# A change to a kernel

A Trainium2 kernel in raw Bass. Each change is traced through the code before it is run; then its result is given, and at the end why.

## The inputs

The reference program's inputs, by name, type and shape:

~~~text
L0_attn_x: float32 [8, 256, 128]
L0_attn_W_in: float32 [256, 128]
L0_attn_W_conv: float32 [128, 1, 4]
L0_attn_b_conv: float32 [128]
L0_attn_W_xproj: float32 [32, 128]
L0_attn_W_dt: float32 [128, 128]
L0_attn_b_dt: float32 [128]
L0_attn_A_log: float32 [128, 16]
L0_attn_ln_gamma: float32 [128]
L0_attn_ln_beta: float32 [128]
L0_attn_W_out: float32 [128, 128]
L0_attn_b_out: float32 [128]
L0_ffn_gate_w: float32 [8, 128]
L0_ffn_gate_up_w: float32 [8, 1024, 128]
L0_ffn_down_w: float32 [8, 128, 512]
~~~

## The kernel

This version passes the check below. Parts that the changes do not touch are left out, as marked.

~~~python
from contextlib import ExitStack
import concourse.bass as bass
from concourse import mybir
ALU = mybir.AluOpType
ACT = mybir.ActivationFunctionType
AX = mybir.AxisListType
F32 = mybir.dt.float32
F32R = mybir.dt.float32r
BF16 = mybir.dt.bfloat16
I32 = mybir.dt.int32
I16 = mybir.dt.int16
U32 = mybir.dt.uint32
P = 128
B, L, D = 8, 256, 128
T = B * L
C = T // P
GROUPS, GC = 4, C // 4
GT = GC * P
E, F, TOPK = 8, 512, 2
FC = F // P
J = TOPK * C
NT = (T * TOPK - E) // P + E
RING = 6
UNROLL = 6
HEAD, TAIL = 7, 2
LOOPS = (NT - TAIL - HEAD) // UNROLL
TURN_AHEAD, TURN_H_AFTER, DOWN_AFTER = 2, 1, 2
assert TURN_AHEAD <= TAIL and DOWN_AFTER <= HEAD
PUT_AFTER = RING + TURN_AHEAD + DOWN_AFTER
PER_SLOT = tuple(len(range(r, NT, RING)) for r in range(RING))
HALVES = slice(0, F // 2), slice(F // 2, F)
GATE_AND_UP = slice(0, F), slice(F, 2 * F)
GU = 2 * F
WCOLS = GU + FC * D
N = 16
TAPS = 4
PAD = TAPS
BLEN = L + PAD
EPS = 1e-5
BC_PARTS = 3
BCR = BC_PARTS * 2 * N
IN_BANK, Z_BANK, DECAY_BANK = 2, 4, 4
DT_BANK, BC_BANK = (6, 6, 6, 0), (7, 7, 7, 1)
Y_AFTER = 3
Y_BANK = (0, 1, 7, 6)
TURN_BANK = (0, 0, 0)
LGT_BANK = 7
LOGITS_BANK = (2, 2, 4, 4)
EARLY_EXPERTS = 5
PE_EXPERTS = 4
FIRST_ON_ACT = 3
START_BANK = 7
ACT_GROUPS = 2
DVE_DELTAS = 3
X_BANK, GATE_BANK, UP_BANK, HT_BANK, RESULT_BANK = 0, (1, 3), (2, 6), 7, (4, 5)
SETUP_BANK = 3, 1, 7
SPLIT_BANK = 5, 6
SPARE_BANK = 1
B_LAG, C_LAG = 5, 4
K_IOTA, K_TRI, K_CENTRE, K_IDENT = 0, P, 2 * P, 3 * P
K_TILE = 4 * P
K_BLOCK = K_TILE + NT
K_P = K_BLOCK + J
K_SEL = K_P + 1
K_COLS = K_SEL + 2 * N
V_BCONV, V_BDT, V_GAMMA, V_BETA, V_CONV = 0, 1, 2, 3, 4
V_ALOG = V_CONV + TAPS
V_COLS = V_ALOG + N
M_INX, M_INZ, M_DT, M_OUT, M_BOUT, M_BC = 0, D, 2 * D, 3 * D, 4 * D, 5 * D
M_GATE = M_BC + BCR
M_COLS = M_GATE + E
assert GU == 2 * FC * D
assert HEAD + LOOPS * UNROLL == NT - TAIL and UNROLL % RING == 0 and UNROLL % 6 == 0
def past(value):
    return not isinstance(value, int) or value > 0
def tile_steps(engine, step):
    for i in range(HEAD):
        step(i, i % UNROLL, lambda k: (i + k) // RING)
    with engine.Fori(0, LOOPS) as m:
        for u in range(UNROLL):
            step(m * UNROLL + (HEAD + u), (HEAD + u) % UNROLL,
                 lambda k: m * (UNROLL // RING) + (HEAD + u + k) // RING)
    for i in range(NT - TAIL, NT):
        step(i, i % UNROLL, lambda k: (i + k) // RING)
def within(t):
    return not isinstance(t, int) or t < NT
def macaron_block(nc, x_in, experts_in, consts_in, vectors_in, mats_in, out):
    with ExitStack() as ctx:
        def sb(name, shape, dt=F32):
            return ctx.enter_context(nc.sbuf_tensor(name, shape, dt))
        def sem(name):
            return ctx.enter_context(nc.semaphore(name))
        xn_dram = [nc.dram_tensor(f"xn_rows_{l}", (T, D), F32).ap() for l in range(2)]
        y_dram = [nc.dram_tensor(f"expert_rows_{l}", (TOPK * T, D), F32).ap() for l in range(2)]
        ps = ctx.enter_context(nc.psum_tensor("ps", [P, 8, 512], F32))
        consts = sb("consts", [P, K_COLS])
        vectors = sb("vectors", [P, V_COLS])
        mats = sb("mats", [P, M_COLS])
        ident = consts[:, K_IDENT:K_IDENT + P]
        tri_b = sb("tri_b", [P, P], BF16)
        ones_b = sb("ones_b", [P, P], BF16)
# ... lines 102 to 142 left out
        slot = sb("slot", [P, C, E])
# ... lines 144 to 146 left out
        JP = J // GROUPS
        iota_x = sb("iota_x", [P, P, JP], BF16)
        tile_x = sb("tile_x", [P, NT, JP], BF16)
        block_b = sb("block_b", [P, J], BF16)
        at_row, at_tile = 0, GROUPS * JP * P // 2
        at_ids = at_tile + J * NT // 2
        in_row = shared[:, at_row:at_tile].bitcast(BF16).rearrange("p (a r j) -> p a r j", a=GROUPS, j=JP)
        in_tile = shared[:, at_tile:at_ids].bitcast(BF16).rearrange("p (g t j) -> p g t j", g=GROUPS, t=NT)
        ids_rhs = shared[:, at_ids:at_ids + J * NT].bitcast(BF16).rearrange(
            "p (v g t j) -> p v g t j", v=2, g=GROUPS, t=NT)
        put_f = sb("put_f", [P, NT])
        put_i = sb("put_i", [P, NT], I32)
        get_i = sb("get_i", [P, NT], I32)
        le_end = sb("le_end", [P, NT, E])
        exp_f = sb("exp_f", [P, NT])
        weights_i = sb("weights_i", [P, NT], I32)
        xg = sb("xg", [P, RING, D])
        xT_hi = sb("xT_hi", [P, 3, P], F32R)
        xT_lo = sb("xT_lo", [P, 3, P], F32R)
        hidden = sb("hidden", [P, 4, F])
        gelu, hact = hidden[:, 0:2], hidden[:, 2:4]
        hT = sb("hT", [P, 3, F])
        ysb = sb("ysb", [P, RING, D])
        ids = sb("ids", [P, NT])
        gate = sb("gate", [P, T])
        ybuf = [rows.rearrange("p (k c d) -> p k c d", k=TOPK, c=GC) for rows in
                [ring_space[:, i * TOPK * GT:(i + 1) * TOPK * GT] for i in range(3)] + [gate[:, 0:TOPK * GT]]]
        delta = xn[:].rearrange("p c d -> p (c d)")
        hc = shared[:, 0:4 * GT].rearrange("p (r t) -> p r t", r=4)
        silu = shared[:, 4 * GT:6 * GT].rearrange("p (r t) -> p r t", r=2)
        soft = shared[:, 0:4 * GT]
        c_row = shared[:, 4 * GT:8 * GT].rearrange("p (r t) -> p r t", r=4)
        bc = sb("bc", [P, T], BF16)
        bc_rest = hidden[0:2 * 2 * N, 2, :]
        rings = ring_space[:, 0:6 * GT].rearrange("p (r t) -> p r t", r=6)
        lgT = shared[0:E, 4 * GT:6 * GT].rearrange("p (r t) -> p r t", r=2)
        out_scaled = shared[:, 0:4 * GT].rearrange("p (q t) -> p q t", q=GROUPS)
        bx, hs = [rings[:, 0], rings[:, 1], gelu[:, 0], gelu[:, 1]], rings[:, 2:6]
        consts_in_s, vectors_in_s, mats_in_s = sem("consts_loaded"), sem("vectors_loaded"), sem("mats_loaded")
        x_loaded = [sem(f"x_loaded_{g}") for g in range(GROUPS)]
# ... lines 187 to 203 left out
        index_ready = sem("index_ready")
        gathered = [sem(f"gathered_{r}") for r in range(RING)]
        scattered = [sem(f"scattered_{r}") for r in range(RING)]
        x_turned, xT_hi_done, xT_ready = sem("x_turned"), sem("xT_hi_done"), sem("xT_ready")
        gate_done, gelu_done = sem("gate_done"), sem("gelu_done")
        up_done, hact_done = sem("up_done"), sem("hact_done")
        h_turned, hT_ready = sem("h_turned"), sem("hT_ready")
        down_done, y_ready = sem("down_done"), sem("y_ready")
        y_loaded = [sem(f"y_loaded_{g}") for g in range(GROUPS)]
        y_scaled = [sem("y_scaled_by_act"), sem("y_scaled_by_pool")]
        x_moved = sem("x_moved")
        xz_done, silu_done, gate_ready = sem("xz_done"), sem("silu_done"), sem("gate_ready")
        proj_done, abs_done, exp_done, log_done = sem("proj_done"), sem("abs_done"), sem("exp_done"), sem("log_done")
        pos_done = sem("pos_done")
        dg_ready, bc_hi_done, bc_rest_done, bc_mid_done, bc_ready = (
            sem("dg_ready"), sem("bc_hi_done"), sem("bc_rest_done"), sem("bc_mid_done"), sem("bc_ready"))
        cb_added, decay_padded, delta_ready = sem("cb_added"), sem("decay_padded"), sem("delta_ready")
        pool_delta_ready, pool_dg_ready = sem("pool_delta_ready"), sem("pool_dg_ready")
        b_spread, c_spread, c_copied, decay_ready = sem("b_spread"), sem("c_spread"), sem("c_copied"), sem("decay_ready")
        bx_ready, h_ready, hc_ready, hc_summed = sem("bx_ready"), sem("h_ready"), sem("hc_ready"), sem("hc_summed")
        yT_ready, y_turned, out_done, out_added = sem("yT_ready"), sem("y_turned"), sem("out_done"), sem("out_added")
        out_scaled_s = sem("out_scaled")
        yvar_ready, yrstd_ready = sem("yvar_ready"), sem("yrstd_ready")
        stored = sem("stored")
        def spread(ap, axis, shape):
            return ap.unsqueeze(axis).to_broadcast(shape)
        def batch_pair(q):
            return xnT[:, 2 * q:2 * q + 2, PAD:BLEN]
        def y_bank(q):
            if isinstance(q, int):
                return ps[:, 7 - q % 2, :]
            return ps[:, bass.ds(q + 5, 1), :].rearrange("p o t -> p (o t)")
        def grp(g):
            return slice(g * GC, (g + 1) * GC)
        def wait_normalised(engine, s, g):
            if s == 0 and g >= FIRST_ON_ACT:
                engine.wait_ge(xn_last_ready, g - FIRST_ON_ACT + 1)
            elif s == 2 and g >= ACT_GROUPS:
                engine.wait_ge(xn_last_ready, GROUPS - FIRST_ON_ACT + g - ACT_GROUPS + 1)
            else:
                engine.wait_ge(xn_ready, (0, FIRST_ON_ACT, FIRST_ON_ACT + GROUPS)[s] + g + 1)
        block = ctx.enter_context(nc.Block())
        @block.sync
        def _(sp):
# ... lines 248 to 254 left out
            for l in range(2):
# ... lines 256 to 260 left out
                if l == 0:
# ... lines 262 to 264 left out
                    sp.dma_start(vectors[:], vectors_in).then_inc(vectors_in_s, 16)
                for r in range(RING):
                    sp.wait_ge(scattered[r], 16 * (l + 1) * PER_SLOT[r])
                for g in range(GROUPS):
# ... lines 269 to 275 left out
        def _(pool):
            order = [0]
            def chain(ins):
                order[0] += 1
                ins.then_inc(pool_order, 1)
                pool.wait_ge(pool_order, order[0])
# ... lines 282 to 286 left out
            def rsqrt(s, g):
                v = grp(g)
                pool.wait_ge(var_ready, s * GROUPS + g + 1)
                pool.tensor_tensor(rstd[:, v], var_e[:, v], neg_half[:, v], ALU.pow).then_inc(rstd_ready, 1)
            def rsqrt_y(g):
                v = grp(g)
                pool.wait_ge(yvar_ready, g + 1)
                pool.tensor_tensor(yrstd[:, v], var_y[:, v], neg_half[:, v], ALU.pow).then_inc(yrstd_ready, 1)
            def ffn(l):
                t0 = l * NT
                def get(t):
                    r = t % RING
                    if t >= RING:
                        pool.wait_ge(x_turned, t0 + t - RING + 1)
                    pool.indirect_dma_start(
                        out=xg[:, r, :], out_offset=None, in_=xn_dram[l],
                        in_offset=bass.IndirectOffsetOnAxis(ap=get_i[:, t:t + 1].bitcast(U32), axis=0),
                        bounds_check=T - 1, oob_is_err=False).then_inc(gathered[r], 16)
                def put(t):
                    pool.wait_ge(y_ready, t0 + t + 1)
                    pool.indirect_dma_start(
                        out=y_dram[l], in_=ysb[:, t % RING, :], in_offset=None,
                        out_offset=bass.IndirectOffsetOnAxis(ap=put_i[:, t:t + 1].bitcast(U32), axis=0),
                        bounds_check=TOPK * T - 1, oob_is_err=False).then_inc(scattered[t % RING], 16)
                pool.wait_ge(index_ready, l + 1)
                for g in range(GROUPS):
                    pool.wait_ge(xn_stored[g], 16 * (l + 1))
                for t in range(RING):
                    get(t)
                for t in range(RING, NT + PUT_AFTER):
                    if t < NT:
                        get(t)
                    if t >= PUT_AFTER:
                        put(t - PUT_AFTER)
            def scale_experts(l, g):
                pool.wait_ge(y_loaded[g], 16 * TOPK * (l + 1))
                pool.tensor_tensor(ybuf[g][:, 1], ybuf[g][:, 1],
                                   spread(half_w[:, 1, grp(g)], 2, [P, GC, D]), ALU.mult).then_inc(y_scaled[1], 1)
            def mamba():
                scale_experts(0, 0)
                scale_experts(0, 1)
                rsqrt(1, 0)
                scale_experts(0, 2)
                rsqrt(1, 1)
                scale_experts(0, 3)
                rsqrt(1, 2)
                rsqrt(1, 3)
                pool.wait_ge(setup_copied, 3)
                pool.wait_ge(xn_ready, FIRST_ON_ACT + GROUPS)
                pool.tensor_tensor(x[:], x[:], spread(out_c[:], 1, [P, C, D]), ALU.add).then_inc(cb_added, 1)
                pool.wait_ge(cb_added, 1)
                for q in range(DVE_DELTAS, GROUPS):
                    cols = slice(q * GT, (q + 1) * GT)
                    pool.wait_ge(log_done, q + 1)
                    pool.wait_ge(pos_done, q + 1)
                    pool.tensor_tensor(delta[:, cols], delta[:, cols], soft[:, cols], ALU.add
                                       ).then_inc(pool_delta_ready, 1)
                    pool.wait_ge(pool_delta_ready, q - DVE_DELTAS + 1)
                    pool.tensor_tensor(gate[:, cols], gate[:, cols], delta[:, cols], ALU.mult).then_inc(pool_dg_ready, 1)
                    pool.wait_ge(pool_dg_ready, q - DVE_DELTAS + 1)
                def step(k, n, ring_new):
                    pool.wait_ge(h_ready, k + 1)
                    pool.wait_ge(c_copied, k + 1)
                    if not ring_new:
                        pool.wait_ge(hc_summed, k - 3)
                    pool.tensor_tensor(hc[:, n % 4, :], hs[:, n % 4, :], c_row[:, n % 4, :],
                                       ALU.mult).then_inc(hc_ready, 1)
                for n in range(N):
                    step(n, n, n < 4)
                with pool.Fori(1, GROUPS) as q:
                    for n in range(N):
                        step(q * N + n, n, False)
            pool.wait_ge(consts_in_s, 16)
            pool.tensor_scalar(minus_ident[:], ident, -1.0, None, ALU.mult).then_inc(minus_ident_ready, 1)
            for g in range(GROUPS):
                rsqrt(0, g)
# ... lines 363 to 372 left out
        def _(act):
            def copy_turned(s, g):
                act.wait_ge(xn_turned, s * GROUPS + g + 1)
                nc.scalar.copy(batch_pair(g), ps[:, TURN_BANK[s] + g % 2, :].rearrange("p (b t) -> p b t", b=2)
                               ).then_inc(xnT_ready, 1)
            order = [0]
            def normalise(s, g):
                act.wait_ge(shift_ready, (FIRST_ON_ACT if s else 0) + g + 1)
                if s:
                    act.wait_ge(xn_stored[g], 16)
                for c in range(g * GC, (g + 1) * GC):
                    i = nc.scalar.activation(xn[:, c, :], x[:, c, :], ACT.Identity, bias=shift[:, c:c + 1],
                                             scale=rstd[:, c:c + 1])
                i.then_inc(xn_ready, 1)
            def copy_logits(g):
                act.wait_ge(lgT_ready, g + 1)
                if g >= 2:
                    act.wait_ge(logits_ready, GROUPS + g - 1)
                nc.scalar.copy(lgT[:, g % 2, :], ps[0:E, LGT_BANK, :]).then_inc(lgT_copied, 1)
            def scale_output(q):
                act.wait_ge(yrstd_ready, q + 1)
                act.wait_ge(out_done, q + 1)
                for c in range(GC):
                    i = nc.scalar.activation(out_scaled[:, q, c * P:(c + 1) * P], ps[:, 2 + q, c * P:(c + 1) * P],
                                             ACT.Copy, scale=yrstd[:, q * GC + c:q * GC + c + 1])
                i.then_inc(out_scaled_s, 1)
            def scale_experts(l, g):
                act.wait_ge(y_loaded[g], 16 * TOPK * (l + 1))
                for c in range(GC):
                    i = nc.scalar.activation(ybuf[g][:, 0, c, :], ybuf[g][:, 0, c, :], ACT.Copy,
                                             scale=half_w[:, 0, g * GC + c:g * GC + c + 1])
                i.then_inc(y_scaled[0], 1)
            def load_table(function, i):
                nc.scalar.activation(table_use[:, i:i + 1], consts[:, 0:1], function)
            def row_ids(l):
                act.wait_ge(in_tile_ready, l + 1)
                nc.scalar.activation(ids_rhs[:, 1], in_tile[:], ACT.Copy, scale=consts[:, K_P:K_P + 1]).then_inc(rows_ready, 1)
            def second_weight(l):
                act.wait_ge(ldiff_ready, l + 1)
                nc.scalar.activation(e2[:], ldiff[:], ACT.Exp).then_inc(e2_ready, 1)
            def ffn(l):
                t0 = l * NT
                def x_hi(t, slot):
                    act.wait_ge(x_turned, t0 + t + 1)
                    if past(t0 + t - 2):
                        act.wait_ge(up_done, t0 + t - 2)
                    nc.scalar.copy(xT_hi[:, slot % 3, :], ps[:, X_BANK, 0:P]).then_inc(xT_hi_done, 1)
                def act_gelu(t, slot):
                    act.wait_ge(gate_done, t0 + t + 1)
                    if past(t0 + t - 1):
                        act.wait_ge(hact_done, 2 * (t0 + t - 1))
                    for half in HALVES:
                        nc.scalar.activation(gelu[:, slot % 2, half], ps[:, GATE_BANK[slot % 2], half], ACT.Gelu
                                             ).then_inc(gelu_done, 1)
                def hT_copy(t, slot):
                    act.wait_ge(h_turned, t0 + t + 1)
                    if past(t0 + t - 2):
                        act.wait_ge(down_done, t0 + t - 2)
                    nc.scalar.copy(hT[:, slot % 3, :], ps[:, HT_BANK, :]).then_inc(hT_ready, 1)
                def step(i, slot, rounds):
                    act_gelu(i, slot)
                    if past(i - TURN_H_AFTER + 1):
                        hT_copy(i - TURN_H_AFTER, slot - TURN_H_AFTER)
                    if within(i + TURN_AHEAD):
                        x_hi(i + TURN_AHEAD, slot + TURN_AHEAD)
                for t in range(TURN_AHEAD):
                    x_hi(t, t)
                tile_steps(act, step)
                for t in range(NT - TURN_H_AFTER, NT):
                    hT_copy(t, t % UNROLL)
            def mamba():
                def input_silu(q):
                    act.wait_ge(xz_done, q + 1)
                    if q >= 2:
                        act.wait_ge(gate_ready, q - 1)
                    nc.scalar.activation(silu[:, q % 2, :], ps[:, IN_BANK + q % 2, :], ACT.Silu,
                                         bias=vectors[:, V_BCONV:V_BCONV + 1]).then_inc(silu_done, 1)
                def split_bc(q):
                    cols = slice(q * GT, (q + 1) * GT)
                    act.wait_ge(proj_done, q + 1)
                    if q < GROUPS - 1:
                        nc.scalar.copy(bc[0:BCR, cols], ps[0:BCR, BC_BANK[q], :]).then_inc(bc_hi_done, 1)
                    nc.scalar.activation(soft[:, cols], ps[:, DT_BANK[q], :], ACT.Abs,
                                         bias=vectors[:, V_BDT:V_BDT + 1]).then_inc(abs_done, 1)
                    if q < GROUPS - 1:
                        act.wait_ge(bc_rest_done, q + 1)
                        nc.scalar.copy(bc[0:2 * 2 * N, cols], bc_rest).then_inc(bc_mid_done, 1)
                def exp_minus(cols, groups):
                    act.wait_ge(abs_done, groups)
                    nc.scalar.activation(soft[:, cols], soft[:, cols], ACT.Exp, scale=-1.0).then_inc(exp_done, 1)
                load_table(ACT.Silu, 0)
                act.wait_ge(setup_mm, 1)
                nc.scalar.copy(conv_w[:].rearrange("p a b -> p (a b)"), ps[:, SETUP_BANK[0], :]).then_inc(setup_copied, 1)
                act.wait_ge(setup_mm, 2)
                nc.scalar.copy(out_w[:], ps[:, SETUP_BANK[1], 0:P]).then_inc(setup_copied, 1)
                for g in range(3):
                    scale_experts(0, g)
# ... lines 470 to 487 left out
                def decay(q, n):
                    from_delta = delta[:, bass.ds(q * GT, GT)].rearrange("p (b t) -> p b t", b=2)[:, :, 1:L]
                    to = ps[:, DECAY_BANK + n % 2, :].rearrange("p (b t) -> p b t", b=2)[:, :, 1:L]
                    nc.scalar.activation(to, from_delta, ACT.Exp, scale=neg_a[:, n:n + 1]).then_inc(decay_ready, 1)
                def copy_c(k, n, first, ring_new):
                    act.wait_ge(c_spread, k + 1)
                    if not ring_new:
                        act.wait_ge(hc_ready, k - 3)
                    if not first:
                        act.wait_ge(h_ready, k)
                    nc.scalar.copy(c_row[:, n % 4, :], ps[:, 2 + n % 2, :]).then_inc(c_copied, 1)
                act.wait_ge(decay_padded, 1)
                act.wait_ge(delta_ready, 1)
# ... lines 501 to 507 left out
                with act.Fori(1, GROUPS - 1) as q:
                    for n in range(N):
                        copy_c(q * N + n, n, False, False)
                        decay(q + (n + 1) // N, (n + 1) % N)
                for n in range(N):
                    copy_c((GROUPS - 1) * N + n, n, False, False)
                    if n + 1 < N:
                        decay(GROUPS - 1, n + 1)
            def hi_part(e):
                act.wait_ge(w_loaded[e], 16)
                nc.scalar.copy(w_hi[:, e, :], w_lo[:, e, :].bitcast(F32)).then_inc(w_hi_done, 1)
            def lo_part(e):
                for i, half in enumerate(GATE_AND_UP):
                    act.wait_ge(w_rest_made, 2 * e + i + 1)
                    nc.scalar.copy(w_lo[:, e, half], ps[:, SPLIT_BANK[i], :]).then_inc(w_lo_done, 1)
            for g in range(GROUPS):
                if g < FIRST_ON_ACT:
# ... lines 525 to 566 left out
        def _(pe):
            def keep_clock(n, bank=SPARE_BANK):
                for _ in range(n):
                    pe.matmul(ps[:, bank, :], ones_b[:], spread(ones_b[:], 1, [P, F // P, P]), start=True, stop=True)
            def turn_group(s, g):
                wait_normalised(pe, s, g)
                if g >= 2:
                    pe.wait_ge(xnT_ready, s * GROUPS + g - 1)
                for c in range(GC):
                    t = pe.transpose(ps[:, TURN_BANK[s] + g % 2, c * P:(c + 1) * P], xn[:, g * GC + c, :], ident)
                t.then_inc(xn_turned, 1)
            flat_hi, flat_lo, flat_down = (w[:].rearrange("p e w -> p (e w)") for w in (w_hi, w_lo, w_down))
            def split_weights(e):
                pe.wait_ge(w_hi_done, e + 1)
                if e == 0:
                    pe.wait_ge(minus_ident_ready, 1)
                for i, half in enumerate(GATE_AND_UP):
                    if e:
                        pe.wait_ge(w_lo_done, 2 * (e - 1) + i + 1)
                    pe.matmul(ps[:, SPLIT_BANK[i], :], ident, w_lo[:, e, half].bitcast(F32), start=True, stop=False)
                    pe.matmul(ps[:, SPLIT_BANK[i], :], minus_ident[:], w_hi[:, e, half],
                              start=False, stop=True).then_inc(w_rest_made, 1)
            def logits(g):
                pe.wait_ge(xnT_ready, g + 1)
                for c in range(GC):
                    at = 2 * g + c // 2, PAD + (c % 2) * P
                    m = pe.matmul(ps[:, LOGITS_BANK[g], (g * GC + c) * E:(g * GC + c + 1) * E],
                                  xnT[:, at[0], at[1]:at[1] + P], mats[:, M_GATE:M_GATE + E],
                                  start=True, stop=True)
                m.then_inc(logits_ready, 1)
            def logits_turned(g):
                pe.wait_ge(xnT_ready, 2 * GROUPS + g + 1)
                if g:
                    pe.wait_ge(lgT_copied, g)
                pe.matmul(ps[0:E, LGT_BANK, :], mats[:, M_GATE:M_GATE + E], batch_pair(g),
                          start=True, stop=True).then_inc(lgT_ready, 1)
            def logits_back(g):
                pe.wait_ge(lgT_copied, g + 1)
                for c in range(GC):
                    m = pe.transpose(ps[:, LOGITS_BANK[g], (g * GC + c) * E:(g * GC + c + 1) * E],
                                     lgT[:, g % 2, c * P:(c + 1) * P], ident[0:E, 0:E])
                m.then_inc(logits_ready, 1)
            def prefix(l):
                pe.wait_ge(picked_ready, l + 1)
                flat = picked[:].rearrange("p c e -> p (c e)")
                w = (C + 1) * E
                pe.matmul(ps[:, 3, 0:w], tri_b[:], flat, start=True, stop=False)
                for s in range(1, C + 1):
                    m = pe.matmul(ps[:, 3, s * E:w], ones_b[:], flat[:, 0:w - s * E], start=False, stop=(s == C))
                m.then_inc(prefix_ready, 1)
            def onehot(l):
                pe.wait_ge(rows_ready, l + 1)
                for g in range(GROUPS):
                    pe.wait_ge(onehot_ready, l * GROUPS + g + 1)
                    for i in range(JP):
                        j = g * JP + i
                        m = pe.matmul(ps[:, 4, 0:2 * NT], in_row[:, g, :, i],
                                      ids_rhs[:, :, g, :, i], start=(j == 0), stop=(j == J - 1))
                    m.then_inc(onehot_used, 1)
            def setup():
                pe.wait_ge(consts_ready, 1)
                for k in range(TAPS):
                    m = pe.transpose(ps[:, SETUP_BANK[0], k * P:(k + 1) * P], conv_rows[:, k, :], ident)
                m.then_inc(setup_mm, 1)
                pe.matmul(ps[:, SETUP_BANK[1], 0:P], consts[:, K_CENTRE:K_CENTRE + P], out_g[:],
                          start=True, stop=True).then_inc(setup_mm, 1)
                pe.matmul(ps[:, SETUP_BANK[2], 0:P], beta_b[:], mats[:, M_OUT:M_OUT + D],
                          start=True, stop=True).then_inc(setup_mm, 1)
            def ffn(l):
                t0 = l * NT
                def turn_x(t, slot, n):
                    r = slot % RING
                    pe.wait_ge(gathered[r], (l * PER_SLOT[r] + n + 1) * 16)
                    if past(t0 + t):
                        pe.wait_ge(xT_ready, t0 + t)
                    pe.transpose(ps[:, X_BANK, 0:P], xg[:, r, :], ident).then_inc(x_turned, 1)
                def split_product(acc, slot, expert, first):
                    hi, lo = (w[:, bass.ds(expert + first, F)] for w in (flat_hi, flat_lo))
                    pe.matmul(acc, xT_hi[:, slot % 3, :], hi, start=True, stop=False)
                    pe.matmul(acc, xT_hi[:, slot % 3, :], lo, start=False, stop=False)
                    return pe.matmul(acc, xT_lo[:, slot % 3, :], hi, start=False, stop=True)
                def gate_up(t, slot):
                    expert = weights_at(slot, GU)
                    pe.wait_ge(xT_ready, t0 + t + 1)
                    if past(t0 + t - 1):
                        pe.wait_ge(gelu_done, 2 * (t0 + t - 1))
                    split_product(ps[:, GATE_BANK[slot % 2], :], slot, expert, 0).then_inc(gate_done, 1)
                    if past(t0 + t - 1):
                        pe.wait_ge(hact_done, 2 * (t0 + t - 1))
                    split_product(ps[:, UP_BANK[slot % 2], :], slot, expert, F).then_inc(up_done, 1)
                def turn_h(t, slot):
                    if past(t0 + t):
                        pe.wait_ge(hT_ready, t0 + t)
                    for f in range(FC):
                        if f % 2 == 0:
                            pe.wait_ge(hact_done, 2 * (t0 + t) + f // 2 + 1)
                        m = pe.transpose(ps[:, HT_BANK, f * P:(f + 1) * P], hact[:, slot % 2, f * P:(f + 1) * P], ident)
                    m.then_inc(h_turned, 1)
                def down(t, slot):
                    expert = weights_at(slot, FC * D)
                    pe.wait_ge(hT_ready, t0 + t + 1)
                    if past(t0 + t - 1):
                        pe.wait_ge(y_ready, t0 + t - 1)
                    for f in range(FC):
                        m = pe.matmul(ps[:, RESULT_BANK[slot % 2], 0:D], hT[:, slot % 3, f * P:(f + 1) * P],
                                      flat_down[:, bass.ds(expert + f * D, D)], start=(f == 0), stop=(f == FC - 1))
                    m.then_inc(down_done, 1)
                def read_expert(t, slot):
                    pe.reg_load(weights_reg[slot % UNROLL], weights_i[0:1, bass.ds(t, 1)])
                def weights_at(slot, width):
                    return pe.snap(weights_reg[slot % UNROLL], min_val=0, max_val=E - 1) * width
                if l:
                    keep_clock(6)
                pe.wait_ge(index_ready, l + 1)
                if l:
                    keep_clock(10)
                read_expert(0, 0)
                for t in range(TURN_AHEAD):
                    turn_x(t, t, 0)
                pe.wait_ge(w_lo_done, 2 * PE_EXPERTS)
                pe.wait_ge(w_lo_by_dve, E - PE_EXPERTS)
                pe.wait_ge(down_loaded, 16)
                def step(i, slot, rounds):
                    if within(i + 1):
                        read_expert(i + 1, slot + 1)
                    gate_up(i, slot)
                    if past(i - TURN_H_AFTER + 1):
                        turn_h(i - TURN_H_AFTER, slot - TURN_H_AFTER)
                    if within(i + TURN_AHEAD):
                        turn_x(i + TURN_AHEAD, slot + TURN_AHEAD, rounds(TURN_AHEAD))
                    if past(i - DOWN_AFTER + 1):
                        down(i - DOWN_AFTER, slot - DOWN_AFTER)
                tile_steps(pe, step)
                for t in range(NT - TURN_H_AFTER, NT):
                    turn_h(t, t % UNROLL)
                for t in range(NT - DOWN_AFTER, NT):
                    down(t, t % UNROLL)
            def mamba():
                def through_w_in(q):
                    if q >= 2:
                        pe.wait_ge(gate_ready, q - 1)
                    pe.wait_ge(xnT_ready, GROUPS + q + 1)
                    for k in range(TAPS):
                        start = PAD - TAPS + 1 + k
                        pe.matmul(ps[:, IN_BANK + q % 2, :], conv_w[:, k, :], xnT[:, 2 * q:2 * q + 2, start:start + L],
                                  start=(k == 0), stop=(k == TAPS - 1))
                    pe.matmul(ps[:, Z_BANK + q % 2, :], mats[:, M_INZ:M_INZ + D], batch_pair(q),
                              start=True, stop=True).then_inc(xz_done, 1)
                def through_w_dt(q):
                    cols = slice(q * GT, (q + 1) * GT)
                    pe.wait_ge(gate_ready, q + 1)
                    if 0 < q < GROUPS - 1:
                        pe.wait_ge(abs_done, q)
                        pe.wait_ge(pos_done, q)
                    pe.matmul(ps[0:BCR, BC_BANK[q], :], mats[:, M_BC:M_BC + BCR], gate[:, cols], start=True, stop=True)
                    pe.matmul(ps[:, DT_BANK[q], :], mats[:, M_DT:M_DT + D], gate[:, cols],
                              start=True, stop=True).then_inc(proj_done, 1)
                setup()
                pe.wait_ge(x_moved, 1)
                pe.wait_ge(setup_copied, 3)
                keep_clock(9)
                for j in range(GROUPS + 2):
# ... lines 729 to 732 left out
                    if j >= 2:
                        through_w_dt(j - 2)
                def spread_b(q, n, first=False):
                    if not first:
                        pe.wait_ge(bx_ready, q * N + n - 1)
                    pe.matmul(ps[:, n % 2, :], sel_b[0:BCR, n:n + 1].to_broadcast([BCR, P]),
                              bc[0:BCR, bass.ds(q * GT, GT)], start=True, stop=True).then_inc(b_spread, 1)
                def spread_c(q, n, first=False):
                    if not first:
                        pe.wait_ge(c_copied, q * N + n - 1)
                    pe.matmul(ps[:, 2 + n % 2, :], sel_b[0:BCR, N + n:N + n + 1].to_broadcast([BCR, P]),
                              bc[0:BCR, bass.ds(q * GT, GT)], start=True, stop=True).then_inc(c_spread, 1)
                def spread_ahead(q, n):
                    spread_b(q + (n + B_LAG) // N, (n + B_LAG) % N)
                    spread_c(q + (n + C_LAG) // N, (n + C_LAG) % N)
                def sum_states(q, n, first):
                    k = q * N + n
                    pe.wait_ge(hc_ready, k + 1)
                    if n == 0 and not first:
                        pe.wait_ge(h_ready, (q - 1) * N + Y_AFTER + 2)
                    pe.matmul(y_bank(q), ident, hc[:, n % 4, :], start=(n == 0), stop=(n == N - 1)
                              ).then_inc(hc_summed, 1)
                pe.wait_ge(bc_ready, GROUPS)
# ... lines 756 to 759 left out
                for n in range(N):
                    sum_states(0, n, True)
                    spread_ahead(0, n)
                with pe.Fori(1, GROUPS - 1) as q:
                    for n in range(N):
                        sum_states(q, n, False)
                        spread_ahead(q, n)
                def y_rows(q):
                    pe.wait_ge(yT_ready, q + 1)
                    for c in range(GC):
                        m = pe.transpose(ps[:, Y_BANK[q], c * P:(c + 1) * P], y_chunk(q, c), ident)
                    m.then_inc(y_turned, 1)
                def through_w_out(q):
                    for c in range(GC):
                        m = pe.matmul(ps[:, 2 + q, c * P:(c + 1) * P], y_chunk(q, c), out_w[:], start=True, stop=True)
                    m.then_inc(out_done, 1)
                def y_chunk(q, c):
                    return xnT[:, 2 * q + c // 2, PAD + (c % 2) * P:PAD + (c % 2 + 1) * P]
                for n in range(N):
                    if n == N - 1:
# ... lines 780 to 784 left out
                        through_w_out(1)
                    sum_states(GROUPS - 1, n, False)
                    if n + B_LAG < N:
                        spread_b(GROUPS - 1, n + B_LAG)
# ... lines 789 to 796 left out
                for j in range(GROUPS + 2):
# ... lines 798 to 801 left out
                    if j >= 2:
                        logits_back(j - 2)
            weights_reg = [pe.alloc_register(f"weights_{r}") for r in range(UNROLL)]
            pe.wait_ge(xnT_padded, 1)
            keep_clock(24, START_BANK)
# ... lines 807 to 825 left out
        def _(dve):
            order = [0]
            def chain(ins):
                order[0] += 1
                ins.then_inc(dve_order, 1)
                dve.wait_ge(dve_order, order[0])
            def statistics(rows, g, ready_sem, var=var_e):
                for c in range(GC):
                    i = dve.bn_stats(stats[:, g * GC + c, :], rows(c))
                chain(i)
                for c in range(GC):
                    i = dve.bn_aggr(mv[:, g * GC + c, :], stats[:, g * GC + c, :])
                chain(i)
                dve.tensor_scalar(var[:, grp(g)], mv[:, grp(g), 1], EPS, None, ALU.add).then_inc(ready_sem, 1)
            def input_statistics(g):
                statistics(lambda c: x[:, g * GC + c, :], g, var_ready)
            def normalise(s, g):
                dve.wait_ge(rstd_ready, s * GROUPS + g + 1)
                if s:
                    dve.wait_ge(xn_stored[g], 16)
                for c in range(g * GC, (g + 1) * GC):
                    i = dve.tensor_scalar(xn[:, c, :], x[:, c, :], mv[:, c, 0:1], rstd[:, c:c + 1],
                                          ALU.subtract, ALU.mult)
                i.then_inc(xn_ready if s == 1 else xn_last_ready, 1)
            def mean_shift(s, g):
                dve.wait_ge(rstd_ready, s * GROUPS + g + 1)
                dve.scalar_tensor_tensor(out=shift[:, grp(g)], in0=mv[:, grp(g), 0], scalar=-1.0, in1=rstd[:, grp(g)],
                                         op0=ALU.mult, op1=ALU.mult).then_inc(shift_ready, 1)
            def route(l):
# ... lines 855 to 885 left out
                chain(dve.tensor_tensor(prod[:], top[:], spread(slot[:], 1, [P, TOPK, C, E]), ALU.mult))
                with nc.allow_low_precision(reason="one term of the sum is not 0, and it is a whole number"):
                    chain(dve.tensor_reduce(slot_i[:].rearrange("p (k c) -> p k c", k=TOPK), prod[:], AX.X, ALU.add))
                dve.tensor_scalar(slot_row[:], slot_i[:], P - 1, None, ALU.bitwise_and)
                chain(dve.tensor_scalar(slot_tile[:], slot_i[:], -P, None, ALU.bitwise_and))
                def blocks(ap, n):
                    return spread(ap.rearrange("p (g j) -> p g j", j=JP), 2, [P, GROUPS, n, JP])
                dve.tensor_tensor(in_tile[:], spread(tile_x[:], 1, [P, GROUPS, NT, JP]), blocks(slot_tile[:], NT),
                                  ALU.is_equal).then_inc(in_tile_ready, 1)
# ... lines 895 to 908 left out
            def second_weights(l):
                dve.wait_ge(e2_ready, l + 1)
                chain(dve.tensor_scalar(den[:], e2[:], 1.0, None, ALU.add))
                chain(dve.reciprocal(den[:], den[:]))
                dve.tensor_scalar(half_w[:, 0], den[:], 0.5, None, ALU.mult)
                chain(dve.tensor_tensor(half_w[:, 1], den[:], e2[:], ALU.mult))
                dve.tensor_scalar(half_w[:, 1], half_w[:, 1], 0.5, None, ALU.mult)
            def lo_part(e):
                dve.wait_ge(w_hi_done, e + 1)
                dve.tensor_tensor(w_lo[:, e, :], w_lo[:, e, :].bitcast(F32), w_hi[:, e, :].bitcast(F32),
                                  ALU.subtract).then_inc(w_lo_by_dve, 1)
            def setup():
                dve.wait_ge(mats_in_s, 16)
                dve.wait_ge(vectors_in_s, 16)
                for k in range(TAPS):
                    dve.tensor_scalar(conv_rows[:, k, :], mats[:, M_INX:M_INX + D], vectors[:, V_CONV + k:V_CONV + k + 1],
                                      None, ALU.mult)
                dve.tensor_scalar(out_g[:], mats[:, M_OUT:M_OUT + D], vectors[:, V_GAMMA:V_GAMMA + 1], None, ALU.mult)
                dve.tensor_copy(beta_b[:], vectors[:, V_BETA:V_BETA + 1].to_broadcast([P, P])).then_inc(consts_ready, 1)
                dve.wait_ge(setup_mm, 3)
                dve.tensor_tensor(out_c[:], ps[:, SETUP_BANK[2], 0:P], mats[:, M_BOUT:M_BOUT + D], ALU.add
                                  ).then_inc(setup_copied, 1)
            def ffn(l):
                t0 = l * NT
                def x_lo(t, slot):
                    dve.wait_ge(xT_hi_done, t0 + t + 1)
                    if past(t0 + t - 2):
                        dve.wait_ge(up_done, t0 + t - 2)
                    dve.tensor_tensor(xT_lo[:, slot % 3, :], ps[:, X_BANK, 0:P], xT_hi[:, slot % 3, :].bitcast(F32),
                                      ALU.subtract).then_inc(xT_ready, 1)
                def h_act(t, slot):
                    dve.wait_ge(up_done, t0 + t + 1)
                    if past(t0 + t - 1):
                        dve.wait_ge(h_turned, t0 + t - 1)
                    for i, half in enumerate(HALVES):
                        dve.wait_ge(gelu_done, 2 * (t0 + t) + i + 1)
                        dve.tensor_tensor(hact[:, slot % 2, half], ps[:, UP_BANK[slot % 2], half], gelu[:, slot % 2, half],
                                          ALU.mult).then_inc(hact_done, 1)
                def y_copy(t, slot, n):
                    r = slot % RING
                    dve.wait_ge(down_done, t0 + t + 1)
                    if past(l * PER_SLOT[r] + n):
                        dve.wait_ge(scattered[r], (l * PER_SLOT[r] + n) * 16)
                    dve.tensor_copy(ysb[:, r, :], ps[:, RESULT_BANK[slot % 2], 0:D]).then_inc(y_ready, 1)
                def step(i, slot, rounds):
                    h_act(i, slot)
                    if within(i + TURN_AHEAD):
                        x_lo(i + TURN_AHEAD, slot + TURN_AHEAD)
                    if past(i - DOWN_AFTER + 1):
                        y_copy(i - DOWN_AFTER, slot - DOWN_AFTER, rounds(-DOWN_AFTER))
                for t in range(TURN_AHEAD):
                    x_lo(t, t)
                tile_steps(dve, step)
                for t in range(NT - DOWN_AFTER, NT):
                    y_copy(t, t % UNROLL, t // RING)
            def add_experts(l, g):
                for k in range(TOPK):
                    dve.wait_ge(y_scaled[k], l * GROUPS + g + 1)
                    i = dve.tensor_tensor(x[:, grp(g), :], x[:, grp(g), :], ybuf[g][:, k], ALU.add)
                    if k == 0:
                        chain(i)
                i.then_inc(x_moved, 1)
                dve.wait_ge(x_moved, l * GROUPS + g + 1)
            def mamba():
                def gate_product(q):
                    dve.wait_ge(silu_done, q + 1)
                    dve.tensor_tensor(gate[:, q * GT:(q + 1) * GT], ps[:, Z_BANK + q % 2, :], silu[:, q % 2, :],
                                      ALU.mult).then_inc(gate_ready, 1)
# ... lines 977 to 1017 left out
                def add_delta(q):
                    cols = slice(q * GT, (q + 1) * GT)
                    dve.wait_ge(log_done, q + 1)
                    dve.tensor_tensor(delta[:, cols], delta[:, cols], soft[:, cols], ALU.add).then_inc(delta_ready, 1)
                def gate_delta(q):
                    cols = slice(q * GT, (q + 1) * GT)
                    dve.wait_ge(delta_ready, q + 1)
                    dve.tensor_tensor(gate[:, cols], gate[:, cols], delta[:, cols], ALU.mult).then_inc(dg_ready, 1)
                def y_add(q, bank=None):
                    dve.wait_ge(hc_summed, (q + 1) * N)
                    at = xnT[:, bass.ds(q * 2, 2), PAD:BLEN]
                    dve.tensor_tensor(at, (y_bank(q) if bank is None else bank).rearrange("p (b t) -> p b t", b=2), at,
                                      ALU.add).then_inc(yT_ready, 1)
                def b_times_input(q, n, ring_new=False):
                    dve.wait_ge(b_spread, q * N + n + 1)
                    if not ring_new:
                        dve.wait_ge(h_ready, q * N + n - 3)
                    dve.tensor_tensor(bx[n % 4], ps[:, n % 2, :], gate[:, bass.ds(q * GT, GT)],
                                      ALU.mult).then_inc(bx_ready, 1)
                def scan(q, n, first):
                    k = q * N + n
                    dve.wait_ge(bx_ready, k + 1)
                    dve.wait_ge(decay_ready, k + 1)
                    if not first:
                        dve.wait_ge(hc_ready, k - 3)
                    dve.tensor_tensor_scan(hs[:, n % 4, :], ps[:, DECAY_BANK + n % 2, :], bx[n % 4], 0.0,
                                           ALU.mult, ALU.add).then_inc(h_ready, 1)
                add_delta(0)
                gate_delta(0)
                dve.wait_ge(dg_ready, 1)
                b_times_input(0, 0, True)
                for n in range(N):
                    if n == N - 1:
# ... lines 1051 to 1054 left out
                    if n + 1 < DVE_DELTAS:
                        add_delta(n + 1)
                    if n % 4 == 3 and n // 4 + 1 < DVE_DELTAS:
                        gate_delta(n // 4 + 1)
                with dve.Fori(1, GROUPS - 1) as q:
# ... lines 1060 to 1070 left out
                def y_statistics(q):
                    dve.wait_ge(y_turned, q + 1)
                    statistics(lambda c: ps[:, Y_BANK[q], c * P:(c + 1) * P], q, yvar_ready, var_y)
                def add_output(q):
                    dve.wait_ge(out_scaled_s, q + 1)
                    dve.tensor_tensor(x[:, grp(q), :].rearrange("p c d -> p (c d)"),
                                      x[:, grp(q), :].rearrange("p c d -> p (c d)"), out_scaled[:, q],
                                      ALU.add).then_inc(out_added, 1)
                    dve.wait_ge(out_added, q + 1)
# ... lines 1080 to 1118 left out
_INS = ["x_rows", "experts", "consts", "vectors", "mats"]
# ... lines 1120 to 1132 left out
def kernel(**inputs):
# ... lines 1134 to 1152 left out
    args = [nc.dram_tensor(f"in_{k}", arrays[k].shape, mybir.dt.from_np(arrays[k].dtype), kind="ExternalInput").ap()
            for k in _INS]
    args.append(nc.dram_tensor("out_rows", (P, C, D), F32, kind="ExternalOutput").ap())
# ... lines 1156 to 1159 left out
~~~

## The check

Each version is built for the chip and then run in the instruction-level simulator with its race detector on. The run must end, and the outputs must be finite and agree with the reference within bounds. A version can fail by a data race, a semaphore race, a deadlock, NaN or inf, wrong values, a read of memory that it has not written, or a refusal by the build. The simulator fills memory that was never written with NaN and refuses most reads of bytes that still belong to an earlier tile.

## Change 1, to the kernel above

~~~diff
--- before.py
+++ after.py
@@ -22,10 +22,10 @@
 NT = (T * TOPK - E) // P + E
 RING = 6
 UNROLL = 6
-HEAD, TAIL = 7, 2
+HEAD, TAIL = 12, 3
 LOOPS = (NT - TAIL - HEAD) // UNROLL
-TURN_AHEAD, TURN_H_AFTER, DOWN_AFTER = 2, 1, 2
-assert TURN_AHEAD <= TAIL and DOWN_AFTER <= HEAD
+TURN_AHEAD, TURN_H_AFTER, DOWN_AFTER = 3, 2, 4
+assert TURN_AHEAD <= TAIL and DOWN_AFTER + RING <= HEAD
 PUT_AFTER = RING + TURN_AHEAD + DOWN_AFTER
 PER_SLOT = tuple(len(range(r, NT, RING)) for r in range(RING))
 HALVES = slice(0, F // 2), slice(F // 2, F)
@@ -52,7 +52,8 @@
 START_BANK = 7
 ACT_GROUPS = 2
 DVE_DELTAS = 3
-X_BANK, GATE_BANK, UP_BANK, HT_BANK, RESULT_BANK = 0, (1, 3), (2, 6), 7, (4, 5)
+X_BANK, GATE_BANK, UP_BANK, HT_BANK, RESULT_BANK = 0, (1, 3), (2, 6), (7, 5), 4
+X_SLOTS = 6
 SETUP_BANK = 3, 1, 7
 SPLIT_BANK = 5, 6
 SPARE_BANK = 1
@@ -161,10 +162,10 @@
         exp_f = sb("exp_f", [P, NT])
         weights_i = sb("weights_i", [P, NT], I32)
         xg = sb("xg", [P, RING, D])
-        xT_hi = sb("xT_hi", [P, 3, P], F32R)
-        xT_lo = sb("xT_lo", [P, 3, P], F32R)
-        hidden = sb("hidden", [P, 4, F])
-        gelu, hact = hidden[:, 0:2], hidden[:, 2:4]
+        xT_hi = sb("xT_hi", [P, X_SLOTS, P], F32R)
+        xT_lo = sb("xT_lo", [P, X_SLOTS, P], F32R)
+        hidden = sb("hidden", [P, 5, F])
+        gelu, hact = hidden[:, 0:2], hidden[:, 2:5]
         hT = sb("hT", [P, 3, F])
         ysb = sb("ysb", [P, RING, D])
         ids = sb("ids", [P, NT])
@@ -225,6 +226,10 @@
         out_scaled_s = sem("out_scaled")
         yvar_ready, yrstd_ready = sem("yvar_ready"), sem("yrstd_ready")
         stored = sem("stored")
+        def x_turn(slot):
+            return ps[:, X_BANK, slot % 2 * P:(slot % 2 + 1) * P]
+        def result(slot):
+            return ps[:, RESULT_BANK, slot % 2 * D:(slot % 2 + 1) * D]
         def spread(ap, axis, shape):
             return ap.unsqueeze(axis).to_broadcast(shape)
         def batch_pair(q):
@@ -414,9 +419,9 @@
                 t0 = l * NT
                 def x_hi(t, slot):
                     act.wait_ge(x_turned, t0 + t + 1)
-                    if past(t0 + t - 2):
-                        act.wait_ge(up_done, t0 + t - 2)
-                    nc.scalar.copy(xT_hi[:, slot % 3, :], ps[:, X_BANK, 0:P]).then_inc(xT_hi_done, 1)
+                    if past(t0 + t - X_SLOTS + 1):
+                        act.wait_ge(up_done, t0 + t - X_SLOTS + 1)
+                    nc.scalar.copy(xT_hi[:, slot % X_SLOTS, :], x_turn(slot)).then_inc(xT_hi_done, 1)
                 def act_gelu(t, slot):
                     act.wait_ge(gate_done, t0 + t + 1)
                     if past(t0 + t - 1):
@@ -428,7 +433,7 @@
                     act.wait_ge(h_turned, t0 + t + 1)
                     if past(t0 + t - 2):
                         act.wait_ge(down_done, t0 + t - 2)
-                    nc.scalar.copy(hT[:, slot % 3, :], ps[:, HT_BANK, :]).then_inc(hT_ready, 1)
+                    nc.scalar.copy(hT[:, slot % 3, :], ps[:, HT_BANK[slot % 2], :]).then_inc(hT_ready, 1)
                 def step(i, slot, rounds):
                     act_gelu(i, slot)
                     if past(i - TURN_H_AFTER + 1):
@@ -637,14 +642,14 @@
                 def turn_x(t, slot, n):
                     r = slot % RING
                     pe.wait_ge(gathered[r], (l * PER_SLOT[r] + n + 1) * 16)
-                    if past(t0 + t):
-                        pe.wait_ge(xT_ready, t0 + t)
-                    pe.transpose(ps[:, X_BANK, 0:P], xg[:, r, :], ident).then_inc(x_turned, 1)
+                    if past(t0 + t - 1):
+                        pe.wait_ge(xT_ready, t0 + t - 1)
+                    pe.transpose(x_turn(slot), xg[:, r, :], ident).then_inc(x_turned, 1)
                 def split_product(acc, slot, expert, first):
                     hi, lo = (w[:, bass.ds(expert + first, F)] for w in (flat_hi, flat_lo))
-                    pe.matmul(acc, xT_hi[:, slot % 3, :], hi, start=True, stop=False)
-                    pe.matmul(acc, xT_hi[:, slot % 3, :], lo, start=False, stop=False)
-                    return pe.matmul(acc, xT_lo[:, slot % 3, :], hi, start=False, stop=True)
+                    pe.matmul(acc, xT_hi[:, slot % X_SLOTS, :], hi, start=True, stop=False)
+                    pe.matmul(acc, xT_hi[:, slot % X_SLOTS, :], lo, start=False, stop=False)
+                    return pe.matmul(acc, xT_lo[:, slot % X_SLOTS, :], hi, start=False, stop=True)
                 def gate_up(t, slot):
                     expert = weights_at(slot, GU)
                     pe.wait_ge(xT_ready, t0 + t + 1)
@@ -655,12 +660,12 @@
                         pe.wait_ge(hact_done, 2 * (t0 + t - 1))
                     split_product(ps[:, UP_BANK[slot % 2], :], slot, expert, F).then_inc(up_done, 1)
                 def turn_h(t, slot):
-                    if past(t0 + t):
-                        pe.wait_ge(hT_ready, t0 + t)
+                    if past(t0 + t - 1):
+                        pe.wait_ge(hT_ready, t0 + t - 1)
                     for f in range(FC):
                         if f % 2 == 0:
                             pe.wait_ge(hact_done, 2 * (t0 + t) + f // 2 + 1)
-                        m = pe.transpose(ps[:, HT_BANK, f * P:(f + 1) * P], hact[:, slot % 2, f * P:(f + 1) * P], ident)
+                        m = pe.transpose(ps[:, HT_BANK[slot % 2], f * P:(f + 1) * P], hact[:, slot % 3, f * P:(f + 1) * P], ident)
                     m.then_inc(h_turned, 1)
                 def down(t, slot):
                     expert = weights_at(slot, FC * D)
@@ -668,7 +673,7 @@
                     if past(t0 + t - 1):
                         pe.wait_ge(y_ready, t0 + t - 1)
                     for f in range(FC):
-                        m = pe.matmul(ps[:, RESULT_BANK[slot % 2], 0:D], hT[:, slot % 3, f * P:(f + 1) * P],
+                        m = pe.matmul(result(slot), hT[:, slot % 3, f * P:(f + 1) * P],
                                       flat_down[:, bass.ds(expert + f * D, D)], start=(f == 0), stop=(f == FC - 1))
                     m.then_inc(down_done, 1)
                 def read_expert(t, slot):
@@ -697,10 +702,12 @@
                     if past(i - DOWN_AFTER + 1):
                         down(i - DOWN_AFTER, slot - DOWN_AFTER)
                 tile_steps(pe, step)
-                for t in range(NT - TURN_H_AFTER, NT):
-                    turn_h(t, t % UNROLL)
-                for t in range(NT - DOWN_AFTER, NT):
-                    down(t, t % UNROLL)
+                turn_h(NT - 2, (NT - 2) % UNROLL)
+                down(NT - 4, (NT - 4) % UNROLL)
+                down(NT - 3, (NT - 3) % UNROLL)
+                turn_h(NT - 1, (NT - 1) % UNROLL)
+                down(NT - 2, (NT - 2) % UNROLL)
+                down(NT - 1, (NT - 1) % UNROLL)
             def mamba():
                 def through_w_in(q):
                     if q >= 2:
@@ -932,24 +939,24 @@
                 t0 = l * NT
                 def x_lo(t, slot):
                     dve.wait_ge(xT_hi_done, t0 + t + 1)
-                    if past(t0 + t - 2):
-                        dve.wait_ge(up_done, t0 + t - 2)
-                    dve.tensor_tensor(xT_lo[:, slot % 3, :], ps[:, X_BANK, 0:P], xT_hi[:, slot % 3, :].bitcast(F32),
+                    if past(t0 + t - X_SLOTS + 1):
+                        dve.wait_ge(up_done, t0 + t - X_SLOTS + 1)
+                    dve.tensor_tensor(xT_lo[:, slot % X_SLOTS, :], x_turn(slot), xT_hi[:, slot % X_SLOTS, :].bitcast(F32),
                                       ALU.subtract).then_inc(xT_ready, 1)
                 def h_act(t, slot):
                     dve.wait_ge(up_done, t0 + t + 1)
-                    if past(t0 + t - 1):
-                        dve.wait_ge(h_turned, t0 + t - 1)
+                    if past(t0 + t - 2):
+                        dve.wait_ge(h_turned, t0 + t - 2)
                     for i, half in enumerate(HALVES):
                         dve.wait_ge(gelu_done, 2 * (t0 + t) + i + 1)
-                        dve.tensor_tensor(hact[:, slot % 2, half], ps[:, UP_BANK[slot % 2], half], gelu[:, slot % 2, half],
+                        dve.tensor_tensor(hact[:, slot % 3, half], ps[:, UP_BANK[slot % 2], half], gelu[:, slot % 2, half],
                                           ALU.mult).then_inc(hact_done, 1)
                 def y_copy(t, slot, n):
                     r = slot % RING
                     dve.wait_ge(down_done, t0 + t + 1)
                     if past(l * PER_SLOT[r] + n):
                         dve.wait_ge(scattered[r], (l * PER_SLOT[r] + n) * 16)
-                    dve.tensor_copy(ysb[:, r, :], ps[:, RESULT_BANK[slot % 2], 0:D]).then_inc(y_ready, 1)
+                    dve.tensor_copy(ysb[:, r, :], result(slot)).then_inc(y_ready, 1)
                 def step(i, slot, rounds):
                     h_act(i, slot)
                     if within(i + TURN_AHEAD):
~~~

### Trace

1. The diff, hunk by hunk.
- Constants: `HEAD, TAIL = 12, 3`; `TURN_AHEAD, TURN_H_AFTER, DOWN_AFTER = 3, 2, 4`.
- Banks: `HT_BANK` becomes (7, 5), `RESULT_BANK` becomes 4, `X_SLOTS = 6` is new.
- SBUF: `xT_hi`, `xT_lo` go to 6 slots, `hidden` to 5 rows, `hact` to 3 slots.
- `x_turn(slot)`: two column halves of bank 0. `result(slot)`: two column halves of bank 4.
- ACT `x_hi`: `up_done` wait at t−5, reads `x_turn`. `hT_copy` reads `HT_BANK[slot % 2]`.
- PE `turn_x`: `xT_ready` wait lowered to t−1, writes `x_turn`. `split_product` uses 6 slots.
- PE `turn_h`: `hT_ready` wait lowered to t−1, alternating banks, `hact` modulo 3.
- PE `down` writes `result`; the PE tail is written out.
- DVE `x_lo`, `h_act` (`h_turned` at t−2), `y_copy` follow.

2. Counts. NT = (4096 − 8) // 128 + 8 = 39. LOOPS = (39 − 3 − 12) // 6 = 4, and 12 + 24 = 36 = NT − TAIL. 3 ≤ 3 and 4 + 6 ≤ 12 hold. PUT_AFTER = 13. All asserts are met.

3. Slot against t. In the loop slot = (12 + u) % 6 = u, with i = 6m + 12 + u, so slot ≡ t modulo 6, negative offsets included. Inside the loop `past` is always true, and the smallest values are positive: at m = 0, u = 0, `y_copy(8)` has n = 8 // 6 = 1 and r = 2, waiting `scattered[2] >= 16`, the put of tile 2. The last trip i = 35 turns tile 38. For l = 1, tile 38 has slot 2 and the next tile 0 has slot 0, both even, so waits at "t−1" miss the last tile there; the phases between lie partly in omitted lines.

4. Space. Growth per partition: 2 × 3 × 512 B + 2048 B = 5120 B. The total cannot be formed, since allocations at lines 102 to 142 are left out. `bc_rest` (row 2) and `gelu` (rows 0, 1) keep their places.

5. Bank 0, PE prologue, l = 0. The loop `for t in range(TURN_AHEAD): turn_x(t, t, 0)` issues:
- `turn_x(0)`: waits `gathered[0] >= 16`; `past(-1)` false; writes `ps[:, 0, 0:128]`; `x_turned` = 1.
- `turn_x(1)`: waits `gathered[1] >= 16`; `past(0)` false, so no `xT_ready` wait; writes `ps[:, 0, 128:256]`.
- `turn_x(2)`: waits `xT_ready >= 1`; writes `ps[:, 0, 0:128]`.

6. The readers. ACT `x_hi(0)` waits only `x_turned >= 1` and copies `ps[:, 0, 0:128]`. DVE `x_lo(0)` waits `xT_hi_done >= 1` and reads the same columns. Is the write of tile 1 ordered against these reads? `turn_x(1)` waits on a gather, and the gathers t < RING wait only on `index_ready` and `xn_stored`. `x_hi(0)` does not wait for `x_turned >= 2`. No semaphore joins them in either direction. The bytes differ, but bank and all four quadrants are the same. The Trainium skill, page "PSUM — Partial Sum Buffer", states that two engines on one bank and quadrant at once collide even at different addresses, with an error and wrong reads, and that the guard must be by bank. The removed line `pe.wait_ge(xT_ready, t0 + t)` held tile 1 until `x_lo(0)` had finished; the new bound drops that.

7. ACT against DVE in bank 0. `x_hi(1)` waits `x_turned >= 2` and reads columns 128:256 right after `x_hi(0)`. `x_lo(0)` is released by that same `x_hi(0)`. With tile 1 no longer behind `xT_ready >= 1`, these two reads are unordered, and the same page counts a ScalarE read with a VectorE read as a collision. `turn_x(2)` is likewise unordered with `x_hi(1)` and `x_lo(1)`.

8. Steady state, i = 12. `turn_x(15)` waits `xT_ready >= 14`; `gate_up(12)` gave `xT_ready >= 13`. `x_lo(14)` raises it to 15, which nothing before `turn_x(15)` requires. `x_lo(14)` sits in DVE step 11 and `h_act(12)` after it, but PE step 12 waits only for `hact_done` of tiles up to 10 (22 increments). The bank conflict stays open in the loop. Byte reuse is closed: tile 13 shares the half with 15, and `xT_ready >= 14` covers `x_lo(13)`, itself behind `x_hi(13)`.

9. Bank 4. `down(t)` waits `y_ready >= t − 1`, covering `y_copy(t − 2)`, the same half. `y_copy(t − 1)` reads the other half. Does another wait cover it? At i = 12, `down(8)` against `y_copy(7)` in DVE step 11, after `h_act(11)`; PE has waited only for `h_act(10)`. Uncovered. In the tail `down(35)`, `down(36)` follow directly: `down(36)` waits `y_ready >= 35` while `y_copy(35)` reads bank 4. A second bank conflict, met later than step 6. The accumulation itself is sound: matmul groups run one after another, and `start=(f == 0)` clears bits, not the other half's data.

10. Banks 7 and 5. `turn_h(t)` waits `hT_ready >= t − 1`, that is `hT_copy(t − 2)`, the last reader of that bank. Bank 5 is also `SPLIT_BANK[0]`; `pe.wait_ge(w_lo_done, 2 * PE_EXPERTS)` precedes the steps and closes it.

11. SBUF rings. `x_hi(t)` and `x_lo(t)` overwrite the slot of t − 6 behind `up_done >= t − 5`, which counts tile t − 6. `h_act(t)` overwrites `hact` of t − 3 behind `h_turned >= t − 2`, which counts tile t − 3. `hT_copy(t)` overwrites t − 3 behind `down_done >= t − 2`. Each is written before its read via `xT_ready`, `hact_done`, `hT_ready`.

12. Cycles? `hT_copy(i − 2)` in ACT step i needs `down(i − 5)`, issued in PE step i − 1; free. Tail: `hT_copy(37)` needs `turn_h(37)` and `down(34)` (step 38). `hT_copy(38)` needs `down_done >= 36`, from `down(35)`, issued before `turn_h(38)`. `down(36)` needs `hT_copy(36)` and `y_copy(34)`, both in step 38. Pool: `get(t)` needs `turn_x(t − 6)` in PE step t − 9; `put(t − 13)` needs `down(t − 13)` in the same step. `y_copy(t)` needs `put(t − 6)` at pool turn t + 7, behind `get(t + 7)`, needing `turn_x(t + 1)` in step t − 2, earlier than `down(t)`. No cycle forms.

13. Weighing. Counts, rings and tail close. An overflow at build from 5120 B more cannot be shown from the printed lines. The first fault is in the prologue of the first `ffn`: the transpose of tile 1 into bank 0 has no order with `x_hi(0)` and `x_lo(0)` reading bank 0, and this lack of order holds on every schedule. The ACT and DVE reads of step 7 come next, then bank 4. The forecast is a data race, reported as a PSUM bank conflict on bank 0.

Verdict before the run: it fails with a data race (chance of passing: 9 in 100).

### Result

The version failed with a data race.

~~~text
PsumBankConflict: PSUM bank conflict (core 0): Activation READ(ps) and the earlier PE WRITE(ps) both use PSUM bank 0, partitions 0-31, and nothing orders them: the earlier instruction is PE instruction #123 and engine Activation is only synchronized with PE instructions through #122.
Prior Instruction I-2170 :  PE Matmult wait:S[gathered_1]>=16 out=[dt.float32@ps_set+128:[[4096, 128], [1, 128]]] in=[dt.float32@consts_set+384:[[616, 128], [1, 128]], dt.float32@xg_set+128:[[768, 128], [1, 128]]] start_tensor_calc=True stop_tensor_calc=True is_transpose=True tile_size=(128, 128) tile_position=(0, 0)  update:S[x_turned]++1
Current Instruction I-1050 : ACT TensorCopy wait:S[x_turned]>=1 out=[dt.float32r@xT_hi_set:[[768, 128], [1, 128]]] in=[dt.float32@ps_set:[[4096, 128], [1, 128]]]  update:S[xT_hi_done]++1
~~~

## Trying a fix

Step 6 found it: the prior instruction I-2170, waiting `gathered_1`, is `turn_x(1)`, PE #123; I-1050, waiting `x_turned` >= 1, is `x_hi(0)`, synchronized only through #122. Both use bank 0. Step 9's slip in bank 4 needs the same one-tile-later bound, so both waits are raised.

~~~diff
--- before.py
+++ after.py
@@ -643,6 +643,6 @@
                     r = slot % RING
                     pe.wait_ge(gathered[r], (l * PER_SLOT[r] + n + 1) * 16)
-                    if past(t0 + t - 1):
-                        pe.wait_ge(xT_ready, t0 + t - 1)
+                    if past(t0 + t):
+                        pe.wait_ge(xT_ready, t0 + t)
                     pe.transpose(x_turn(slot), xg[:, r, :], ident).then_inc(x_turned, 1)
                 def split_product(acc, slot, expert, first):
@@ -671,6 +671,6 @@
                     expert = weights_at(slot, FC * D)
                     pe.wait_ge(hT_ready, t0 + t + 1)
-                    if past(t0 + t - 1):
-                        pe.wait_ge(y_ready, t0 + t - 1)
+                    if past(t0 + t):
+                        pe.wait_ge(y_ready, t0 + t)
                     for f in range(FC):
                         m = pe.matmul(result(slot), hT[:, slot % 3, f * P:(f + 1) * P],
~~~

`turn_x(t)` now follows `x_lo(t - 1)`, itself behind `x_hi(t - 1)`; `down(t)` follows `y_copy(t - 1)`. In PE step i these are `x_lo(i + 2)` and `y_copy(i - 5)`, both in DVE step i - 1, so no cycle forms; the tail's downs also alternate with copies. No space is added. Banks 7 and 5 hold one tile each, and six expert registers just suffice. The remaining risk is a fault in left-out lines. Chance of passing: 88 in 100.

The patched version passed the check.

The run confirms that the patched version builds and passes; it was not run on a chip. The patch cures the bank 0 conflict. The `y_ready` hunk was not tested alone, and the bank 4 conflict that it closes by the code was never reported. Given up are the overlaps of `turn_x(t)` with the reads of tile t - 1 and of `down(t)` with `y_copy(t - 1)`. The column halves stay but no longer allow either; the deeper pipeline stays.

## Why change 1 failed

The rule that decides it stands in the message and in the Trainium skill, page "PSUM — Partial Sum Buffer": two engines must be kept apart per bank and quadrant, even on disjoint columns. In the original kernel `pe.wait_ge(xT_ready, t0 + t)` gave that order.

By that page a chip raises a collision error when the two accesses overlap in time, and the colliding reads mostly return wrong data (not run).

The trace in hindsight. Steps 5 and 6 decided it and hold, naming the pair that the message reports.

Step 4 rested on left-out allocations; the changed version built and ran, so the extra 5120 B fit. Step 3 left the l = 1 boundary to omitted lines, yet printed ones close two of its cases: `gate_up(38)` waits `xT_ready >= 39` and `down(38)` waits `hT_ready >= 39` on PE beforehand. Step 11 is false at that boundary for `xT_hi` and `xT_lo`: 39 is not a multiple of 6, so tiles 0 to 2 of l = 1 overwrite the slots of tiles 36 to 38, not those of t − 6, and `up_done` >= 34 to 36 does not count these. No race follows, since `x_hi` also waits for `x_turned`, the transposes of l = 1 stand behind `gate_up(38)` on PE, and `x_lo` follows `x_hi`. The conflicts of steps 7 to 9 were not shown by a run, since the check stopped at the first one. The patched version orders both bank 0 and bank 4, and its run ended, so its stricter waits form no cycle.

To carry over. When a change double-buffers PSUM in column halves of one bank and lowers a wait by one tile, check each engine's accesses against every other engine's accesses to the other half as well, reads against reads included: ordering is needed per bank and quadrant, not per byte. The first trips, where the lowered wait vanishes, show it soonest.
